# A change to a kernel

A Trainium2 kernel in raw Bass. Each change is traced through the code before it is run; then its result is given, and at the end why.

## The inputs

From the reference program:

~~~python
kernel_name = 'mk_hybrid_d1_jaxref_r8_fc9cd8'
~~~

The reference program's inputs, by name, type and shape:

~~~text
L0_attn_a_x: float32 [1, 1024, 256]
L0_attn_a_wq: float32 [2048, 256]
L0_attn_a_wk: float32 [512, 256]
L0_attn_a_wv: float32 [512, 256]
L0_attn_a_wo: float32 [256, 2048]
L0_attn_b_in_proj_w: float32 [1156, 256]
L0_attn_b_conv_w: float32 [640, 4]
L0_attn_b_conv_b: float32 [640]
L0_attn_b_dt_bias: float32 [4]
L0_attn_b_A_log: float32 [4]
L0_attn_b_D: float32 [4]
L0_attn_b_norm_w: float32 [512]
L0_attn_b_out_proj_w: float32 [256, 512]
L0_ffn_gate_w: float32 [8, 256]
L0_ffn_w_up: float32 [704, 256]
L0_ffn_w_gate: float32 [704, 256]
L0_ffn_w_down: float32 [256, 704]
L0_ffn_up_A: float32 [8, 16, 256]
L0_ffn_up_B: float32 [8, 704, 16]
L0_ffn_gate_A: float32 [8, 16, 256]
L0_ffn_gate_B: float32 [8, 704, 16]
L0_ffn_down_A: float32 [8, 16, 704]
L0_ffn_down_B: float32 [8, 256, 16]
~~~

## The kernel

This version passes the check below. Parts that the changes do not touch are left out, as marked.

~~~python
from contextlib import ExitStack
import numpy as np
import concourse.bass as bass
from concourse import mybir
F32 = mybir.dt.float32
F32R = mybir.dt.float32r
BF16 = mybir.dt.bfloat16
U16 = mybir.dt.uint16
U32 = mybir.dt.uint32
ALU = mybir.AluOpType
ACT = mybir.ActivationFunctionType
AX = mybir.AxisListType
P = 128
T = 1024
NT = T // P
D = 256
KB = D // P
# ... lines 18 to 47 left out
INNER, NH, STATE, CONV = 512, 4, 64, 4
CB = 6
INP_COLS = INNER + INNER + 2 * P
C_ID, C_AFTER, C_UPTO, C_ONES = (P * i for i in range(4))
# ... lines 52 to 55 left out
PR_CS = PR_GW + KB * EXPERTS
CS_LO, CS_RA, CS_RB, CS_LA, CS_LB = (PR_CS + n for n in (0, 1, 5, 9, 17))
PR_END = PR_CS + 25
# ... lines 59 to 63 left out
FB_DA = FB_DN + D
FB = FB_DA + ER
F_DB = F_BLK + HB * FB
F_END = F_DB + D
F_CUTS = [0] + [F_BLK + b * FB for b in range(HB + 1)] + [F_END]
M_IN, M_OUT = 0, KB * INP_COLS
M_END = M_OUT + NH * D
M_CUTS = [0, 2 * KB * P, 6 * KB * P, M_OUT, M_END]
def build(nc, ins, out, phases=4):
    ctx = ExitStack()
    with ctx:
# ... lines 75 to 82 left out
        def at(name, shape, dt, offset):
            return nc.alloc_sbuf_tensor_at(name, shape, dt, offset=offset)
# ... lines 85 to 89 left out
        par = keep("params", [P, PR_END], F32)
        x = keep("x_resid", [P, NT, D], F32)
# ... lines 92 to 104 left out
        A_W = A_PR + -(-(3 * NB_Q * KBLK * 4) // 32) * 32 + 1056
        A_Q = A_W + 32768
        A_O = A_Q + 16384
# ... lines 108 to 114 left out
        ones = cf[:, C_ONES:C_ONES + P]
        PS = ctx.enter_context(nc.psum_tensor("psum", [P, 8, 512], F32))
        def bank(i):
            return PS[:, i, :]
        xT = at("xT_hl", [P, 2, KB, T], F32R, A_X)
        xn_in_xT = at("xn", [P, 2, KB, T], F32, A_X)
        def f32(ap):
            return ap.bitcast(F32)
# ... lines 123 to 137 left out
        def layer_norm(x_ready, xt_free, banks, banks_free):
            turn = ln_turns.pop(0)
            def xn(t):
                h, i = divmod(t, HT)
                return xn_in_xT[:, i // KB, i % KB, HALF * h:HALF * h + D]
# ... lines 143 to 151 left out
            def veps_dve(e, h):
                need(e, "aggr", HT * (h + 1))
                e.tensor_scalar(veps[:, HT * h:HT * h + HT], mv[:, HT * h:HT * h + HT, 1], LN_EPS, None,
                                ALU.add).then_inc(LN["veps"], 1)
# ... lines 156 to 160 left out
            def norm_dve(e, h):
                xt_free(e, h)
                need(e, "rstd", h + 1)
                for t in range(HT * h, HT * h + HT):
                    e.tensor_scalar(xn(t), x[:, t, :], mv[:, t, 0:1], rstd[:, t:t + 1],
                                    ALU.subtract, ALU.mult).then_inc(LN["xn"], 1)
# ... lines 167 to 195 left out
        def attention():
# ... lines 197 to 201 left out
            qT = at("qT", [P, T, GROUP], F32, A_Q)
# ... lines 203 to 206 left out
            wo_hl = at("wo_hl", [P, 2, 2, GROUP, D], F32R, A_WO)
# ... lines 208 to 269 left out
            def sync(e):
                for n, name in enumerate(loads):
# ... lines 272 to 277 left out
                    if n == 3:
                        e.dma_start(cb_bits[:, :], ins["cb"]).then_inc(s_cb, 16)
                        e.dma_start(par[:, :], ins["par"]).then_inc(s_par, 16)
# ... lines 281 to 299 left out
            def pe(e):
# ... lines 301 to 386 left out
                def project(n):
# ... lines 388 to 392 left out
                    for h in range(GROUP):
                        m = three(e, bank(7)[:, 0:D], lambda w: oT_hl[:, w, h, t * P:(t + 1) * P],
# ... lines 395 to 415 left out
            def act(e):
# ... lines 417 to 433 left out
                def exps(u):
# ... lines 435 to 438 left out
                    for n in range(parts):
                        m = e.activation(p[:, n, :], p[:, n, :], ACT.Exp, bias=NEGM[0:rows, u % 4, n:n + 1],
# ... lines 441 to 454 left out
                e.activation(gw_hl[:, 0:GW_PARTS // 2], par[:, PR_GW:PR_CS], ACT.Copy).then_inc(s_gwh, 1)
# ... lines 456 to 482 left out
            def dve(e):
# ... lines 484 to 507 left out
                def row_max(u):
# ... lines 509 to 518 left out
                    e.tensor_tensor(masked, bank(u % 2)[0:rows, 0:n].rearrange("p (n k) -> p n k", n=parts),
                                    (cb[0:rows, B_M0:B_M1] if j == 0 else cb[0:rows, B_M1:B_END])
                                    .rearrange("p (n k) -> p n k", n=parts), ALU.add).then_inc(s_mask, 1)
# ... lines 522 to 524 left out
                    e.tensor_reduce(NEGM[0:rows, u % 4, 0:parts], masked, AX.X, ALU.max, negate=True).then_inc(s_max, 1)
# ... lines 526 to 534 left out
                e.tensor_tensor(gw_hl[:, GW_PARTS // 2:GW_PARTS], par[:, PR_GW:PR_CS], f32(gw_hl[:, 0:GW_PARTS // 2]),
# ... lines 536 to 546 left out
                def add(n):
# ... lines 548 to 550 left out
                    e.tensor_tensor(x[:, n % NT, :], bank(7)[:, 0:D], x[:, n % NT, :], ALU.add).then_inc(s_add, 1)
                for i in range(STEPS):
# ... lines 553 to 558 left out
                    if i in y_tile:
                        add(y_tile[i])
# ... lines 561 to 568 left out
            def pool(e):
# ... lines 570 to 578 left out
                def normalise(u):
# ... lines 580 to 582 left out
                    if units[u][1] == 0:
                        e.tensor_tensor(p, p, spread(r, P), ALU.mult).then_inc(s_nrm, 1)
# ... lines 585 to 589 left out
                    e.tensor_tensor(wide, p[:, :, SINK:KBLK], spread(r, KB_WIN), ALU.mult)
                    e.tensor_tensor(z[:, :, 0:SINK], p[:, :, 0:SINK], spread(r, SINK), ALU.mult).then_inc(s_nrm, 1)
# ... lines 592 to 629 left out
        assert A_V + 2 * F_END * 4 <= A_W and A_W + F_END * 4 <= A_Q
        F_EVENTS = dict(lg=2, lgt=2, lgr=2, lgc=2, m8=NT, ix=NT, ixf=2, hot=4, mt=1, mtT=1, gm=1, dg=1, nm=1, nmc=1, ex=SLOTS, sum=1,
                        rs=1, wt=1, wb=4, wbc=4, u=4, uhi=4, ulo=4, mk=4, mk0=2, mk1=4, um_dve=4, um_pool=12,
                        da=2, dd0=4, dd=2, dh=2, dl=2, y=2, add=4)
        F_EVENTS |= {n: 2 * HB for n in "a b d sil0 sil1 t0 t1 ch0 ch1 mix mxh mxl".split()} | dict(chh=4 * HB, chl=4 * HB)
        FS = {n: sem(f"ffn_{n}") for n in F_EVENTS}
        def ffn(tag, first, before):
            um_hl = at(f"{tag}_um", [P, 2, SLOTS, 2, 2, HALF], F32R, A_Q)
            wb = at(f"{tag}_wb", [P, SLOTS, T], F32, A_Q + 32768)
            mT = at(f"{tag}_mT", [P, 3, T], BF16, A_Q + 40960)
            hot = at(f"{tag}_hot", [P, SLOTS, NT, P], BF16, A_Q + 47104)
            U_CH = A_Q + 51200
# ... lines 642 to 712 left out
            def top(e, h):
# ... lines 714 to 723 left out
                if h:
                    e.tensor_reduce(MT, m8[:, :, 0:2].rearrange("p t k -> p k t"), AX.X, ALU.max).then_inc(FS["mt"], 1)
# ... lines 726 to 770 left out
            def pe(e):
# ... lines 772 to 791 left out
                e.matmul(bank(7)[:, P:P + 2], ones[0:2, :], DG, start=True, stop=True).then_inc(FS["nm"], 1)
                lora_a(e, 1, (1,))
                need(e, "ex", SLOTS)
                e.matmul(bank(7)[:, P + 2:P + 4], ones, SUM, start=True, stop=True).then_inc(FS["sum"], 1)
# ... lines 796 to 809 left out
                def down(i):
# ... lines 811 to 819 left out
                    if b == HB - 1:
                        m.then_inc(FS["da"], 1)
                    if h == 1 and b == 0:
                        need(e, "add", 2)
                    need(e, "mxl", i + 1)
                    for t in range(HT):
                        m = three(e, bank(4 + t // 2)[:, (t % 2) * D:(t % 2 + 1) * D],
                                  lambda w: mix_hl[:, i % 2, w, t * P:(t + 1) * P],
                                  lambda w: blk(w, b, FB_DN, D),
                                  b == 0 and t % 2 == 0, False, skip_group_check=True)
                    m.then_inc(FS["d"], 1)
                def lora_down(h):
                    weights(e, [NPIECE - 1])
                    need(e, "dl", h + 1)
                    for t in range(HT):
                        m = three(e, bank(4 + t // 2)[:, (t % 2) * D:(t % 2 + 1) * D],
                                  lambda w: d_hl[:, w, t * P:(t + 1) * P], lambda w: w_hl[:, w, F_DB:F_DB + D],
# ... lines 837 to 854 left out
            def act(e):
# ... lines 856 to 878 left out
                for s in range(SLOTS):
                    e.activation(EX[:, s, :], m8[:, :, s], ACT.Exp, bias=NM[:, s:s + 1],
                                 accum_out=SUM[:, s:s + 1]).then_inc(FS["ex"], 1)
                def silu(i, s):
                    need(e, "ab"[s], i + 1)
                    if i >= 1:
                        need(e, f"t{s}", i)
                    e.activation(sil[:, s, :], bank(i % 2), ACT.Silu).then_inc(FS[f"sil{s}"], 1)
# ... lines 887 to 890 left out
                for h in range(2):
                    silu(0, h)
# ... lines 893 to 908 left out
                for i in range(N + 1):
                    if i == HB + 2:
                        lora_hi(0)
                    if 1 <= i < N:
                        silu(i, 0)
                    if i >= 2:
                        silu(i - 1, 1)
# ... lines 916 to 925 left out
            def dve(e):
# ... lines 927 to 936 left out
                def a_lo(h):
                    for which in range(2):
                        need(e, "uhi", 2 * h + which + 1)
                        e.scalar_tensor_tensor(out=us_hl[:, h, which, LO, :], in0=bank(4 + which), scalar=ALPHA,
                                               in1=f32(us_hl[:, h, which, HI, :]), op0=ALU.mult,
# ... lines 942 to 947 left out
                def gated(i, s):
# ... lines 949 to 951 left out
                    e.tensor_tensor(tt[:, s, :], bank(2 + i % 2), sil[:, s, :], ALU.mult).then_inc(FS[f"t{s}"], 1)
# ... lines 953 to 962 left out
                for which in range(2):
                    for w in (HI, LO):
                        e.tensor_tensor(um_hl[:, 0, 0, which, w, :], f32(us_hl[:, 0, which, w, :]),
                                        mT[:, 0, half(0)], ALU.mult).then_inc(FS["um_dve"], 1)
                top(e, 1)
                need(e, "mtT", 1)
                e.tensor_reduce(GM, bank(7)[0:2, 0:P], AX.X, ALU.max, negate=True).then_inc(FS["gm"], 1)
                need(e, "gm", 1)
                e.tensor_scalar(DG, ident[0:2, 0:2], GM, None, ALU.mult).then_inc(FS["dg"], 1)
# ... lines 972 to 978 left out
                e.tensor_tensor(WT, EX, spread(RS, NT), ALU.mult).then_inc(FS["wt"], 1)
# ... lines 980 to 983 left out
                def slot(i, s):
# ... lines 985 to 993 left out
                    e.tensor_tensor(ch[:, i % 2, s, :], tt[:, s, :], wb[:, s, half(h)], ALU.mult).then_inc(FS[f"ch{s}"], 1)
# ... lines 995 to 1002 left out
                def lora_mask(h):
                    need(e, "da", h + 1)
# ... lines 1005 to 1007 left out
                    for s in range(SLOTS):
                        e.scalar_tensor_tensor(out=dd[:, s, :], in0=bank(6 + s), scalar=ALPHA, in1=mT[:, s, half(h)],
                                               op0=ALU.mult, op1=ALU.mult).then_inc(FS["dd0"], 1)
                    need(e, "dd0", 2 * (h + 1))
                    e.tensor_tensor(dd[:, 2, :], dd[:, 0, :], dd[:, 1, :], ALU.add).then_inc(FS["dd"], 1)
                    need(e, "dh", h + 1)
                    e.tensor_tensor(d_hl[:, LO, :], dd[:, 2, :], f32(d_hl[:, HI, :]), ALU.subtract).then_inc(FS["dl"], 1)
                def add(h):
                    need(e, "y", h + 1)
                    for b in range(2):
                        t = HT * h + 2 * b
                        e.tensor_tensor(x[:, t:t + 2, :], bank(4 + b).rearrange("p (t n) -> p t n", t=2),
                                        x[:, t:t + 2, :], ALU.add).then_inc(FS["add"], 1)
                for i in range(N + 1):
# ... lines 1022 to 1025 left out
                    if i == HB + 2:
                        add(0)
# ... lines 1028 to 1043 left out
                add(1)
            def pool(e):
# ... lines 1046 to 1049 left out
                def masked(h, s):
                    for which in range(2):
                        for w in (HI, LO):
                            e.tensor_tensor(um_hl[:, h, s, which, w, :], f32(us_hl[:, h, which, w, :]),
                                            mT[:, (0, 2)[s], half(h)], ALU.mult).then_inc(FS["um_pool"], 1)
# ... lines 1055 to 1062 left out
                for i in range(N):
# ... lines 1064 to 1073 left out
                    e.tensor_tensor(mix[:, i % 2, :], ch[:, i % 2, 0, :], ch[:, i % 2, 1, :], ALU.add).then_inc(FS["mix"], 1)
# ... lines 1075 to 1079 left out
            phase.update(sync=sync, pe=pe, act=act, dve=dve, pool=pool, split0=split0,
# ... lines 1081 to 1083 left out
                         x_ready=lambda e, t: need(e, "add", t // 2 + 1),
                         xt_free=lambda e, h: need(e, "a", HB * (h + 1)),
                         free=lambda e: need(e, "add", 4),
                         banks_free=lambda e: need(e, "t1", N - 1),
                         um0_done=lambda e: need(e, "b", HB), um1_done=lambda e: need(e, "b", N),
                         tt_done=lambda e: need(e, "ch1", N), base_done=lambda e: need(e, "t1", N))
            return phase
        def mixer(before):
            GAP = A_V + 2 * F_END * 4
            m_raw = at("ssd_w_raw", [P, M_END], F32, A_Q)
            W0 = 2 * KB * P
            assert M_CUTS[1] == W0 and M_CUTS[2] - M_CUTS[1] == M_CUTS[3] - M_CUTS[2] == 2 * W0
            w0 = [at(f"ssd_w0_{n}", [P, W0], F32R, o)[:, :] for n, o in (("hi", A_Q + 14336), ("lo", A_Q + 73728))]
            wz_hl = at("ssd_w_z_hl", [P, 2, 2 * W0], F32R, A_Q + 16384)
            wc_hl = at("ssd_w_conv_hl", [P, 2, 2 * W0], F32R, A_Q + 24576)
            w_out = [at(f"ssd_w_out_{n}", [P, NH * D], F32R, o)[:, :] for n, o in (("hi", GAP), ("lo", A_Q + 75776))]
            assert 4 * M_END <= 14336
            sd = at("ssd_small", [P, 13 * 32], F32, GAP + 4096)
            assert GAP + 4096 + 13 * 128 <= A_W
            zs = at("silu_z", [P, NH, T], F32, A_W + 8192)
            dt_in = at("dt_in", [P, T], F32, A_W + 24576)
            cb_pre = at("conv_cb", [P, T], F32, A_W + 28672)
            xs = at("xs", [P, NH, T], F32, A_Q + 32768)
            xsD = at("xs_D", [P, NH, T], F32, A_Q + 49152)
            bcT = at("bcT", [P, 2, T], F32, A_Q + 65536)
            halo = small[:, 0:CB * (CONV - 1)].rearrange("p (b k) -> p b k", b=CB)
            parts = small[:, 64:64 + CB * (CONV - 1)].rearrange("p (b k) -> p b k", b=CB)
            carry = small[:, 32:32 + CB * (CONV - 1)].rearrange("p (b k) -> p b k", b=CB)
            V, AV, E1, U1, L1, D1, Z1, N1, R1, SP, DT, DA, RL = (sd[:, 32 * i:32 * i + 32] for i in range(13))
            AN, VE, RI = sm[:, 0:4], sm[:, 8:16], sm[:, 16:24]
            slots = ([A_Q + 2048 * i for i in range(7)] + [A_Q + 16384 + 2048 * i for i in range(8)]
                     + [A_W + 2048 * i for i in range(4)] + [A_W + 24576, A_W + 26624, A_W + 28672])
            def pair(name, dt=F32):
                return [at(f"{name}{n}", [P, NH, P], dt, slots.pop(0))[:, :, :] for n in range(2)]
            slots = slots[2:4] + slots[6:]
            a_rep = at("a_repeated", [P, P], F32, A_Q)[:, :]
            cm = at("cumsum_hl", [P, P], F32R, A_Q + 512)[:, :]
# ... lines 1121 to 1126 stand in the diff
            g2 = [at(f"gated_sq{n}", [P, NH, P], F32, slots.pop(0))[:, :, :] for n in range(2)]
            g_hi = at("g_hi", [P, NH, P], F32R, slots.pop(0))[:, :, :]
            g_lo = at("g_lo", [P, NH, P], F32R, slots.pop(0))[:, :, :]
            st_t = at("state_decayed", [P, NH, P], F32, A_W + 30720)[:, :, :]
            assert not slots
            btok = at("b_tok", [P, 2, P], F32, A_Q + 80384)
            assert A_Q + 81408 <= 229344
            TAPS = CONV - 1
            SUMMED = NT - 2
            dst = lambda b: cb_pre[:, :] if b == 0 else xs[:, b - 2, :]
            names = ("xda cs cm rhs mb sel gs da raw wh wl bcz ip tap ipz part carry join cv sl xd dt dt_dve dt_pool dt_act de L G xt X xdd wt ce Y St st1 st y g ghi glo g2 ss "
                     "ve ri O fin bt").split()
            S = {n: sem(f"ssd_{n}") for n in names}
            ln = layer_norm(before["x_ready"], before["xt_free"], ((0, 2), (1, 3)),
                            lambda e, h: before["banks_free"](e) if h == 0 else e.wait_ge(S["ipz"], 5))
            phase = {"next": {}}
            upto = cf[:, C_UPTO:C_UPTO + P]
            DT_DONE = 11
            NB = CB + NH
            order = ([(b, 0) for b in (0, 1, 6, 7, 8, 9, 2, 3, 4, 5)]
                     + [(b, 1) for b in (1, 0, 2, 3, 4, 5, 6, 7, 8, 9)])
            IN_BANK = [0, 2, 1, 3, 6, 1, 2, 4, 5, 0, 6, 1, 3, 2, 4, 5, 6, 7, 6, 7]
            is_conv = lambda b: b != 1 and b < CB
            convs = [n for n, (b, h) in enumerate(order) if is_conv(b)]
            others = [n for n, (b, h) in enumerate(order) if not is_conv(b)]
            NC = len(convs)
            CONV_RUNS = ((0,), (1,), (2, 3), (4,), (5,), (6, 7), (8, 9))
            def cv_at(i, tap):
                done = 0
                for run in CONV_RUNS:
                    if i in run:
                        return done + (tap - 1) * len(run) + run.index(i) + 1
                    done += TAPS * len(run)
            def cv_count(i):
                return cv_at(i - 1, TAPS)
# ... lines 1162 to 1180 left out
            def w_hi_out(e):
                for h in range(NH):
                    o = M_OUT + h * D
                    m = e.activation(w_out[HI][:, h * D:(h + 1) * D], m_raw[:, o:o + D], ACT.Copy,
                                     scale=par[:, PR_NW + h:PR_NW + h + 1])
                m.then_inc(S["wh"], 1)
            def w_lo_out(e):
                e.wait_ge(S["wh"], W_ORDER.index("out") + 1)
                for h in range(NH):
                    o = M_OUT + h * D
                    m = e.scalar_tensor_tensor(out=w_out[LO][:, h * D:(h + 1) * D], in0=m_raw[:, o:o + D],
                                               scalar=par[:, PR_NW + h:PR_NW + h + 1],
                                               in1=f32(w_out[HI][:, h * D:(h + 1) * D]), op0=ALU.mult, op1=ALU.subtract)
# ... lines 1194 to 1223 left out
                    in_proj(e, n)
            def half(h):
                return slice(HALF * h, HALF * h + HALF)
            def tile(c):
                return slice(P * c, P * c + P)
            def sync(e):
                before["um0_done"](e)
                for n in range(4):
                    e.dma_start(m_raw[:, piece(n)], ins["ssd"][:, piece(n)]).then_inc(S["raw"], 16)
            def pe(e):
                for n in range(4, 7):
                    in_proj(e, n)
                before["free"](e)
                in_proj(e, 7)
                ln["tr"](e, 1)
                in_proj(e, 8)
                in_proj(e, 9)
                ln["ready"](e, 1)
                for n in range(10, 12):
                    in_proj(e, n)
                bank_taken(e, 10)
                for t in range(NT):
                    m = e.transpose(bank(7)[:, t * NH:(t + 1) * NH], dt_in[0:NH, t * P:(t + 1) * P], ident[0:NH, 0:NH])
                m.then_inc(S["dt"], 1)
                for n in range(12, 16):
                    in_proj(e, n)
                e.wait_ge(S["dt_pool"], DT_DONE)
                e.matmul(bank(0)[:, 0:P], a_rep, upto, start=True, stop=True)
                e.matmul(bank(0)[:, P:P + NT * NH], ones, a_rep[:, 0:NT * NH], start=True, stop=True).then_inc(S["cs"], 1)
                for n in range(16, 2 * NB):
                    in_proj(e, n)
                def keep_busy(n):
                    for _ in range(n):
                        e.matmul(bank(6), identb, cb[:, 0:512], start=True, stop=True)
                def decays(c):
# ... lines 1259 to 1265 stand in the diff
                        e.wait_ge(S["ce"], c)
                    rows = rhs_cs.rearrange("p h l -> p (h l)")
                    e.matmul(bank(0), sel[:, c % 2, :], rows, start=True, stop=False)
                    e.matmul(bank(0), identb, mask_b.rearrange("p h l -> p (h l)"), start=False, stop=True)
                    e.matmul(bank(1), sel[0:2 * NT * NH, c % 2, :], rows[0:2 * NT * NH, :], start=True,
                             stop=True).then_inc(S["de"], 1)
                    if c == 0:
                        e.wait_ge(S["cv"], cv_count(8))
                        e.wait_ge(S["sl"], NC // 2)
                        e.wait_ge(S["bcz"], 1)
                    else:
                        e.wait_ge(S["bt"], c)
                    e.matmul(bank(2)[:, 0:P], bcT[:, 0, tile(c)], bcT[:, 1, tile(c)], start=True, stop=True)
                    e.transpose(bank(2)[:, P:2 * P], bcT[:, 0, tile(c)], ident).then_inc(S["G"], 1)
                    if c:
                        e.wait_ge(S["X"], c)
                    for h in range(NH):
                        m = e.transpose(bank(3)[:, tile(h)], xs[:, h, tile(c)], ident)
                    m.then_inc(S["xt"], 1)
                    if c == 0:
                        e.wait_ge(S["ipz"], len(others))
                        keep_busy(10)
                        e.wait_ge(S["cv"], cv_count(NC))
                def outputs(c):
                    e.wait_ge(S["ce"], c + 1)
                    if c:
                        e.wait_ge(S["st"], c)
                        e.wait_ge(S["y"], c)
                    e.wait_ge(S["X"], c + 1)
                    for h in range(NH):
                        m = e.matmul(bank(4)[:, tile(h)], xd[c % 2][:, h, :], wt[c % 2][:, h, :], start=h == 0,
                                     stop=c == 0 and h == NH - 1, skip_group_check=True)
                    if c:
                        for h in range(NH):
                            m = e.matmul(bank(4)[:, tile(h)], st[c % 2][:, h, :], ce[c % 2][:, h, :], start=False,
                                         stop=h == NH - 1, skip_group_check=True)
                    m.then_inc(S["Y"], 1)
                    if c < NT - 1:
                        e.wait_ge(S["xdd"], c + 1)
                        e.wait_ge(S["bt"], c + 1)
                        e.matmul(bank(5), btok[:, c % 2, :], xdd[c % 2].rearrange("p h l -> p (h l)"),
                                 start=True, stop=True).then_inc(S["St"], 1)
                def project(c):
                    if c == 0:
                        e.wait_ge(S["wl"], W_ORDER.index("out") + 1)
# ... lines 1311 to 1320 stand in the diff
                    for h in range(NH):
                        m = three(e, bank(6 + c % 2)[:, 0:D], lambda w: (g_hi, g_lo)[w][:, h, :],
                                  lambda w: w_out[w][:, h * D:(h + 1) * D], h == 0, h == NH - 1)
                    m.then_inc(S["O"], 1)
                for i in range(NT + 3):
                    if i < NT:
                        decays(i)
                    if i >= 3:
                        project(i - 3)
                    if i == NT + 1:
                        early(phase, "tr0", e)
                    if 1 <= i <= NT:
                        outputs(i - 1)
                for stage in ("logits0", "lora_a0", "logits_tr0", "base_x0"):
                    early(phase, stage, e)
            def act(e):
                def last_tap(n):
                    b, h = order[n]
                    e.wait_ge(S["ip"], n + 1)
                    if n == 0:
                        before["tt_done"](e)
                    if h == 0:
                        e.activation(halo[:, b, :], bank(IN_BANK[n])[:, HALF - TAPS:HALF], ACT.Copy)
                    tap = PR_CW + CONV * b + CONV - 1
                    e.activation(dst(b)[:, half(h)], bank(IN_BANK[n]), ACT.Identity, scale=par[:, tap:tap + 1],
                                 bias=par[:, PR_CB + b:PR_CB + b + 1]).then_inc(S["tap"], 1)
                def dt_copy(n):
                    b, h = order[n]
                    e.wait_ge(S["ip"], n + 1)
                    e.activation(dt_in[0:NH, half(h)], bank(IN_BANK[n])[0:NH, :], ACT.Copy).then_inc(S["ipz"], 1)
                def silu_z(n):
                    b, h = order[n]
                    e.wait_ge(S["ip"], n + 1)
                    e.activation(zs[:, b - CB, half(h)], bank(IN_BANK[n]), ACT.Silu).then_inc(S["ipz"], 1)
                def silu(i):
                    b, h = order[convs[i]]
                    e.wait_ge(S["cv"], cv_count(i + 1))
                    if h:
                        e.wait_ge(S["join"], CONVS.index(b) + 1)
                    if b == 0:
                        e.wait_ge(S["bcz"], 1)
                        for n, rows in enumerate((slice(STATE, P), slice(0, STATE))):
                            m = e.activation(bcT[0:STATE, n, half(h)], cb_pre[rows, half(h)], ACT.Silu)
                        m.then_inc(S["sl"], 1)
                        return
                    e.activation(dst(b)[:, half(h)], dst(b)[:, half(h)], ACT.Silu).then_inc(S["sl"], 1)
                last_tap(0)
                dt_copy(1)
                for n in range(2, 6):
                    silu_z(n)
                last_tap(6)
                last_tap(7)
                ln["hi"](e, 1)
                silu(0)
                last_tap(8)
                last_tap(9)
                silu(1)
                dt_copy(10)
                e.activation(AN, par[:, PR_AL:PR_AL + NH], ACT.Exp).then_inc(S["dt_act"], 1)
                last_tap(11)
                e.wait_ge(S["dt_dve"], 2)
                e.activation(E1, AV, ACT.Exp, scale=-1.0).then_inc(S["dt_act"], 1)
                last_tap(12)
                e.wait_ge(S["dt_pool"], 2)
                e.activation(L1, U1, ACT.Ln).then_inc(S["dt_act"], 1)
                last_tap(13)
                last_tap(14)
                silu(2)
                silu_z(16)
                silu(3)
                silu_z(17)
                silu(4)
# ... lines 1393 to 1402 stand in the diff
                        e.wait_ge(S["de"], c + 1)
                        if c >= 2:
                            e.wait_ge(S["xdd"], c - 1)
                            e.wait_ge(S["ce"], c - 1)
                        e.activation(Lm[c % 2].rearrange("p h l -> p (h l)"), bank(0), ACT.Exp).then_inc(S["L"], 1)
                        e.wait_ge(S["G"], c + 1)
                        if c >= 2:
                            e.wait_ge(S["St"], c - 1)
                        e.activation(btok[:, c % 2, :], bank(2)[:, P:2 * P], ACT.Copy).then_inc(S["bt"], 1)
                        e.activation(bank(1), bank(1), ACT.Exp).then_inc(S["L"], 1)
                        e.wait_ge(S["xt"], c + 1)
                        if c >= 2:
                            e.wait_ge(S["Y"], c - 1)
                        if c == 0:
                            e.wait_ge(S["dt_pool"], DT_DONE)
                        for h in range(NH):
                            m = e.activation(xd[c % 2][:, h, :], bank(3)[:, tile(h)], ACT.Copy,
                                             scale=DT[:, c * NH + h:c * NH + h + 1])
                        m.then_inc(S["X"], 1)
                    if 2 <= i <= NT - 1:
                        c = i - 1
                        e.wait_ge(S["st"], c)
                        for h in range(NH):
# ... lines 1426 to 1434 stand in the diff
                                     scale=par[:, PR_D + NH - 1:PR_D + NH]).then_inc(S["xda"], 1)
                    if i >= 2:
                        c = i - 2
                        e.wait_ge(S["g"], c + 1)
                        if c:
                            e.wait_ge(S["O"], c)
                        e.activation(g_hi, gy[c % 2], ACT.Copy).then_inc(S["ghi"], 1)
                        if c >= 2:
                            e.wait_ge(S["ss"], c - 1)
                        e.activation(g2[c % 2], gy[c % 2], ACT.Square).then_inc(S["g2"], 1)
                early(phase, "hi0", e)
            def dve(e):
                ln["stats"](e, *range(HT, NT))
                ln["veps"](e, 1)
                def conv(*run):
                    for n, d in enumerate(range(1, CONV)):
                        for i in run:
                            b, h = order[convs[i]]
                            src = bank(IN_BANK[convs[i]])
                            out = dst(b)[:, half(h)]
                            tap = par[:, PR_CW + CONV * b + CONV - 1 - d:PR_CW + CONV * b + CONV - d]
                            e.wait_ge(S["tap"], i + 1)
                            if n:
                                e.wait_ge(S["cv"], cv_at(i, n))
                            e.scalar_tensor_tensor(out=out[:, d:HALF], in0=src[:, 0:HALF - d], scalar=tap,
                                                   in1=out[:, d:HALF], op0=ALU.mult, op1=ALU.add).then_inc(S["cv"], 1)
                conv(0)
                ln["norm"](e, 1)
                conv(1)
                ln["lo"](e, 1)
                conv(2, 3)
                e.wait_ge(S["dt"], 1)
                e.tensor_tensor(t3(V), t3(bank(7)[:, 0:NT * NH]), repeat(par[:, PR_DTB:PR_DTB + NH], NT),
                                ALU.add).then_inc(S["dt_dve"], 1)
                e.wait_ge(S["dt_dve"], 1)
                e.scalar_tensor_tensor(out=AV, in0=V, scalar=-1.0, in1=V, op0=ALU.mult,
                                       op1=ALU.max).then_inc(S["dt_dve"], 1)
                conv(4)
# ... lines 1473 to 1490 stand in the diff
                    if i >= 4:
                        c = i - 4
                        e.wait_ge(S["O"], c + 1)
# ... lines 1494 to 1501 stand in the diff
                        e.wait_ge(S["bt"], c + 1)
                        e.wait_ge(S["L"], 2 * c + 1)
                        e.tensor_tensor(wt[c % 2], repeat(bank(2)[:, 0:P], NH), Lm[c % 2], ALU.mult).then_inc(S["wt"], 1)
                        e.wait_ge(S["L"], 2 * c + 2)
                        e.tensor_tensor(ce[c % 2], bank(1).rearrange("p (h l) -> p h l", h=NH),
                                        repeat(bcT[:, 1, tile(c)], NH), ALU.mult).then_inc(S["ce"], 1)
                    if 2 <= i < NT + 2:
# ... lines 1509 to 1514 stand in the diff
                        if c < NT - 1:
                            e.wait_ge(S["St"], c + 1)
                            add = bank(5).rearrange("p (h l) -> p h l", h=NH)
                            if c:
                                e.wait_ge(S["st1"], c)
                                e.wait_ge(S["Y"], c)
                                e.tensor_tensor(new, add, st_t, ALU.add).then_inc(S["st"], 1)
                            else:
                                e.tensor_copy(new, add).then_inc(S["st"], 1)
                        e.wait_ge(S["Y"], c + 1)
                        if c >= 2:
                            e.wait_ge(S["glo"], c - 1)
                            e.wait_ge(S["g2"], c - 1)
                        e.wait_ge(S["xd"], (NH - 1) * (1 if c < HT else 2))
                        e.wait_ge(S["xda"], 1 if c < HT else 2)
                        e.tensor_tensor(gy[c % 2], bank(4).rearrange("p (h l) -> p h l", h=NH), xsD[:, :, tile(c)],
                                        ALU.add).then_inc(S["y"], 1)
                    if i == NT + 3:
                        early(phase, "logits_copy0", e)
                    if i >= 4:
                        c = i - 4
                        e.wait_ge(S["ri"], c + 1)
                        e.scalar_tensor_tensor(out=x[:, c, :], in0=bank(6 + c % 2)[:, 0:D], scalar=RI[:, c:c + 1],
                                               in1=x[:, c, :], op0=ALU.mult, op1=ALU.add).then_inc(S["fin"], 1)
                        early(phase, "stats", e, c)
                        if c == HT - 1:
                            early(phase, "veps0", e)
                    if i == NT:
                        early(phase, "norm0", e)
                    if i == NT + 1:
                        early(phase, "lo0", e)
            t3 = lambda a: a.rearrange("p (t h) -> p t h", h=NH)
            def pool(e):
                before["free"](e)
                e.memset(bcT[:, :, :], 0.0).then_inc(S["bcz"], 1)
                ln["rstd"](e, 1)
                for i, b in enumerate(CONVS):
                    e.wait_ge(S["tap"], i + 1)
                    tap = lambda k: par[:, PR_CW + CONV * b + k:PR_CW + CONV * b + k + 1]
                    e.tensor_scalar(carry[:, b, :], halo[:, b, :], tap(0), None, ALU.mult)
                    e.tensor_scalar(parts[:, b, 0:2], halo[:, b, 1:3], tap(1), None, ALU.mult)
                    e.tensor_scalar(parts[:, b, 2:3], halo[:, b, 2:3], tap(2), None, ALU.mult).then_inc(S["part"], 1)
                    e.wait_ge(S["part"], 2 * i + 1)
                    e.tensor_tensor(carry[:, b, 0:2], carry[:, b, 0:2], parts[:, b, 0:2], ALU.add).then_inc(S["part"], 1)
                    e.wait_ge(S["part"], 2 * i + 2)
                    e.tensor_tensor(carry[:, b, 0:1], carry[:, b, 0:1], parts[:, b, 2:3], ALU.add).then_inc(S["carry"], 1)
                def make_xd(i):
# ... lines 1562 to 1564 left out
                    e.tensor_scalar(xsD[:, n, half(h)], xs[:, n, half(h)], par[:, PR_D + n:PR_D + n + 1], None,
                                    ALU.mult).then_inc(S["xd"], 1)
                done = [0]
                def step(i):
                    i.then_inc(S["dt_pool"], 1)
                    done[0] += 1
                    e.wait_ge(S["dt_pool"], done[0])
                def join(i):
                    b, h = order[convs[NC // 2 + i]]
                    out = dst(b)[:, HALF:HALF + TAPS]
                    e.wait_ge(S["cv"], cv_count(NC // 2 + i + 1))
                    e.wait_ge(S["carry"], i + 1)
                    e.tensor_tensor(out, out, carry[:, b, :], ALU.add).then_inc(S["join"], 1)
                e.wait_ge(S["dt_dve"], 2)
                step(e.tensor_scalar(RL, V, 0.0, None, ALU.max))
                e.wait_ge(S["dt_act"], 2)
                step(e.tensor_scalar(U1, E1, 1.0, None, ALU.add))
                step(e.tensor_scalar(D1, U1, -1.0, None, ALU.add))
                step(e.tensor_scalar(Z1, D1, 0.0, None, ALU.is_equal))
                step(e.tensor_tensor(N1, D1, Z1, ALU.add))
                step(e.tensor_scalar(AN, AN, -1.0, None, ALU.mult))
                e.wait_ge(S["dt_dve"], 3)
                step(e.tensor_tensor(SP, R1, E1, ALU.mult))
                e.wait_ge(S["dt_act"], 3)
                step(e.tensor_tensor(N1, L1, Z1, ALU.add))
                step(e.tensor_tensor(SP, N1, SP, ALU.mult))
                step(e.tensor_tensor(DT, SP, RL, ALU.add))
                e.wait_ge(S["wl"], len(W_ORDER))
                wide = [P, 4, NT, NH]
                step(e.tensor_tensor(a_rep.rearrange("p (q t h) -> p q t h", q=4, h=NH),
                                     DT.rearrange("p (o t h) -> p o t h", o=1, h=NH).broadcast_to(wide),
                                     AN.rearrange("p (o u h) -> p o u h", o=1, u=1).broadcast_to(wide), ALU.mult))
                e.wait_ge(S["ip"], 12)
                e.tensor_scalar(mask_b, repeat(upto, NH), -1.0, -MASKED, ALU.add, ALU.mult).then_inc(S["mb"], 1)
                join(0)
                e.wait_ge(S["cm"], 2)
                for h in range(NH):
# ... lines 1602 to 1607 stand in the diff
                    join(i + 1)
                for i in range(NT + 4):
                    if i == NT:
                        early(phase, "rstd0", e)
                    if i >= 4:
                        c = i - 4
                        e.wait_ge(S["ve"], c + 1)
# ... lines 1615 to 1620 stand in the diff
                            e.wait_ge(S["St"], c - 1)
                        e.tensor_tensor(xdd[c % 2], xd[c % 2], Lm[c % 2][:, :, P - 1:P].broadcast_to([P, NH, P]),
                                        ALU.mult).then_inc(S["xdd"], 1)
                    if c < NH - 1:
                        make_xd(NC // 2 + 1 + c)
                    if 1 <= i <= NT:
# ... lines 1627 to 1639 stand in the diff
            def banks_free2(e):
                e.wait_ge(S["ce"], NT)
                e.wait_ge(S["bt"], NT)
                e.wait_ge(S["y"], NT)
            phase.update(early_stages(ln))
            phase.update(w_hi0=w_hi0, w_lo0=w_lo0, w_hi_out=w_hi_out, w_lo_out=w_lo_out, w_hi_in=w_hi_in,
                         w_lo_z=w_lo_z, w_lo_conv=w_lo_conv, in_proj0=in_proj0, in_proj_z0=in_proj_z0)
            phase.update(sync=sync, pe=pe, act=act, dve=dve, pool=pool, spare=5, banks_free=banks_free,
                         banks_free2=banks_free2, us_free=lambda e: e.wait_ge(S["y"], NT),
                         x_ready=lambda e, t: e.wait_ge(S["fin"], t + 1),
                         xt_free=lambda e, h: e.wait_ge(S["ip"], 2 * NB),
                         free=lambda e: e.wait_ge(S["fin"], NT))
            return phase
        att = attention()
        chain = [att]
        if phases >= 2:
            chain.append(ffn("f0", True, chain[-1]))
        if phases >= 3:
            chain.append(mixer(chain[-1]))
        if phases >= 4:
            chain.append(ffn("f1", False, chain[-1]))
        for front, behind in zip(chain, chain[1:]):
            front["next"].update(behind)
        block = ctx.enter_context(nc.Block())
        @block.sync
        def _(e):
            for h in range(2):
                rows = ins["x"][HALF * h:HALF * h + HALF, :].rearrange("(t p) d -> p t d", p=P)
                e.dma_start(x[:, HT * h:HT * h + HT, :], rows).then_inc(s_x[h], 16)
                if h == 0:
                    e.dma_start(cf, ins["cf"]).then_inc(s_cf, 16)
            for ph in chain:
                ph["sync"](e)
            last = chain[-1]
            for t in range(0, NT, 2):
# ... lines 1675 to 1701 left out
def constants():
    r, c = np.arange(P)[:, None], np.arange(P)[None, :]
    cf = np.concatenate([r == c, r > c, r <= c, np.ones((P, P))], 1)
# ... lines 1705 to 1721 left out
def pack(i):
# ... lines 1723 to 1745 left out
    par = [cw.reshape(CB, P, CONV).transpose(1, 0, 2), cbias.reshape(CB, P).T,
# ... lines 1747 to 1749 left out
    return {
        "x": a["attn_a_x"].reshape(T, D), "cf": cf, "cb": cb,
        "par": np.concatenate([flat(np.ascontiguousarray(p)) for p in par], 1),
# ... lines 1753 to 1758 left out
def kernel(**inputs):
# ... lines 1760 to 1765 left out
    out = nc.dram_tensor("out_x", (T, D), F32, kind="ExternalOutput").ap()
    build(nc, ins, out)
    r = run_bass_kernel_spmd(nc, [arrays], core_ids=[0])
    return r.results[0]["out_x"].reshape(1, T, D)
~~~

## The check

Each version is built for the chip and then run in the instruction-level simulator with its race detector on. The run must end, and the outputs must be finite and agree with the reference within bounds. A version can fail by a data race, a semaphore race, a deadlock, NaN or inf, wrong values, a read of memory that it has not written, or a refusal by the build. The simulator fills memory that was never written with NaN and refuses most reads of bytes that still belong to an earlier tile.

## Change 1, to the kernel above

~~~diff
--- before.py
+++ after.py
@@ -1121,6 +1121,7 @@
             rhs_cs = at("cumsum_rhs", [P, NH, P], F32R, A_Q + 1024)[:, :, :]
             sel = at("cumsum_sel", [P, 2, P], F32R, A_Q + 3072)
             mask_b = at("mask_bf16", [P, NH, P], BF16, A_Q + 73728)[:, :, :]
+            g2s = at("gated_sq_sum", [P, 2, P], F32, A_Q + 74752)
             Lm, xd, xdd, wt = (pair(n) for n in ("decay", "x_dt", "x_dt_decay", "w_mix"))
             CONVS = [0] + list(range(2, CB))
             ce, st, gy = (pair(n) for n in ("c_exp", "state", "gated"))
@@ -1259,7 +1260,6 @@
                     e.wait_ge(S["sel"], c + 1)
                     if c == 0:
                         e.wait_ge(S["rhs"], 1)
-                        e.wait_ge(S["da"], 1)
                         e.wait_ge(S["mb"], 1)
                         e.wait_ge(S["cv"], cv_count(6))
                     else:
@@ -1311,10 +1311,11 @@
                     if c >= 2:
                         e.wait_ge(S["fin"], c - 1)
                     folded = c < SUMMED
-                    e.wait_ge(S["gs"] if folded else S["g2"], 2 * (c + 1) if folded else c + 1)
+                    e.wait_ge(S["gs" if folded else "g2"], c + 1)
                     heads = 1 if folded else NH
                     for h in range(heads):
-                        m = e.matmul(bank(6 + c % 2)[:, D:D + 1], g2[c % 2][:, h, :], ones[:, 0:1], start=h == 0,
+                        squares = g2s[:, c % 2, :] if folded else g2[c % 2][:, h, :]
+                        m = e.matmul(bank(6 + c % 2)[:, D:D + 1], squares, ones[:, 0:1], start=h == 0,
                                      stop=h == heads - 1)
                     m.then_inc(S["ss"], 1)
                     e.wait_ge(S["glo"], c + 1)
@@ -1393,10 +1394,10 @@
                 silu_z(18)
                 last_tap(15)
                 silu_z(19)
-                silu(5)
-                silu(6)
-                e.wait_ge(S["cm"], 2)
-                e.activation(DA, bank(0)[:, P:P + NT * NH], ACT.Exp).then_inc(S["da"], 1)
+                for i in range(NC // 2, NC):
+                    silu(i)
+                e.wait_ge(S["cm"], 3)
+                e.activation(DA, DA, ACT.Exp).then_inc(S["da"], 1)
                 for i in range(NT + 2):
                     c = i
                     if c < NT:
@@ -1426,9 +1427,6 @@
                             m = e.activation(st_t[:, h, :], st[c % 2][:, h, :], ACT.Copy,
                                              scale=DA[:, c * NH + h:c * NH + h + 1])
                         m.then_inc(S["st1"], 1)
-                    if i == 0:
-                        for n in range(7, NC):
-                            silu(n)
                     if i in (0, HT - 1):
                         h = i // (HT - 1)
                         e.activation(xsD[:, NH - 1, half(h)], xs[:, NH - 1, half(h)], ACT.Copy,
@@ -1473,18 +1471,12 @@
                 e.wait_ge(S["dt_pool"], 5)
                 e.reciprocal(R1, N1).then_inc(S["dt_dve"], 1)
                 conv(5)
-                def select(c):
-                    if c >= 2:
-                        e.wait_ge(S["de"], c - 1)
-                    e.tensor_scalar(sel[:, c % 2, :], f32(cm), par[:, CS_LA + c:CS_LA + c + 1],
-                                    par[:, CS_LB + c:CS_LB + c + 1], ALU.mult, ALU.add).then_inc(S["sel"], 1)
                 e.wait_ge(S["cs"], 1)
                 e.tensor_copy(cm, bank(0)[:, 0:P]).then_inc(S["cm"], 1)
                 e.wait_ge(S["cm"], 1)
                 e.scalar_tensor_tensor(out=cm, in0=f32(cm), scalar=par[:, CS_LO:CS_LO + 1], in1=bank(0)[:, 0:P],
                                        op0=ALU.mult, op1=ALU.add).then_inc(S["cm"], 1)
-                e.wait_ge(S["cm"], 2)
-                select(0)
+                e.tensor_copy(DA, bank(0)[:, P:P + NT * NH]).then_inc(S["cm"], 1)
                 conv(6, 7)
                 conv(8, 9)
                 for i in range(NT + 4):
@@ -1494,8 +1486,6 @@
                         e.tensor_scalar(VE[:, c:c + 1], bank(6 + c % 2)[:, D:D + 1], 1.0 / INNER, 1e-5, ALU.mult,
                                         ALU.add).then_inc(S["ve"], 1)
                     c = i
-                    if c + 1 < NT:
-                        select(c + 1)
                     if c < NT:
                         if c >= 2:
                             e.wait_ge(S["Y"], c - 1)
@@ -1509,6 +1499,12 @@
                         c = i - 2
                         e.wait_ge(S["ghi"], c + 1)
                         e.tensor_tensor(g_lo, gy[c % 2], f32(g_hi), ALU.subtract).then_inc(S["glo"], 1)
+                        if c < SUMMED:
+                            e.wait_ge(S["g2"], c + 1)
+                            if c >= 2:
+                                e.wait_ge(S["ss"], c - 1)
+                            e.tensor_reduce(g2s[:, c % 2, :], g2[c % 2].rearrange("p h l -> p l h"), AX.X,
+                                            ALU.add).then_inc(S["gs"], 1)
                     if 1 <= i <= NT:
                         c = i - 1
                         new = st[(c + 1) % 2]
@@ -1602,6 +1598,12 @@
                     m = e.tensor_scalar(rhs_cs[:, h, :], f32(cm), par[:, CS_RA + h:CS_RA + h + 1],
                                         par[:, CS_RB + h:CS_RB + h + 1], ALU.mult, ALU.add)
                 m.then_inc(S["rhs"], 1)
+                def select(c):
+                    if c >= 2:
+                        e.wait_ge(S["de"], c - 1)
+                    e.tensor_scalar(sel[:, c % 2, :], f32(cm), par[:, CS_LA + c:CS_LA + c + 1],
+                                    par[:, CS_LB + c:CS_LB + c + 1], ALU.mult, ALU.add).then_inc(S["sel"], 1)
+                select(0)
                 join(1)
                 for i in range(1, NH):
                     make_xd(i)
@@ -1615,6 +1617,7 @@
                         e.tensor_tensor(RI[:, c:c + 1], VE[:, c:c + 1], minus_half[:, 0:1], ALU.pow).then_inc(S["ri"], 1)
                     c = i
                     if c < NT - 1:
+                        select(c + 1)
                         e.wait_ge(S["X"], c + 1)
                         e.wait_ge(S["L"], 2 * c + 1)
                         if c >= 2:
@@ -1627,13 +1630,6 @@
                         c = i - 1
                         e.wait_ge(S["y"], c + 1)
                         e.tensor_tensor(gy[c % 2], gy[c % 2], zs[:, :, tile(c)], ALU.mult).then_inc(S["g"], 1)
-                    if 2 <= i < SUMMED + 2:
-                        c = i - 2
-                        e.wait_ge(S["g2"], c + 1)
-                        q = g2[c % 2]
-                        e.tensor_tensor(q[:, 0:2, :], q[:, 0:2, :], q[:, 2:4, :], ALU.add).then_inc(S["gs"], 1)
-                        e.wait_ge(S["gs"], 2 * c + 1)
-                        e.tensor_tensor(q[:, 0, :], q[:, 0, :], q[:, 1, :], ALU.add).then_inc(S["gs"], 1)
             def banks_free(e):
                 e.wait_ge(S["L"], 2 * NT)
                 e.wait_ge(S["st"], NT - 1)
~~~

### Trace

1. The diff, hunk by hunk:
   - New `g2s`, [P,2,P] F32 at A_Q+74752.
   - PE `decays(0)` loses `e.wait_ge(S["da"], 1)`.
   - PE `project` waits `gs` >= c+1 and reads `g2s[:, c % 2, :]` for c < 6.
   - ACT runs silu(5..9) before its loop, waits `cm` >= 3, and applies Exp to DA in place instead of reading bank(0).
   - ACT loses silu(7..9) at i == 0.
   - DVE loses `select(0)` and gains `tensor_copy(DA, bank(0)[:, P:P+32])`, which makes `cm` 3.
   - DVE loses `select(c + 1)` in its loop.
   - DVE gains a reduce of g2 into g2s, incrementing `gs`.
   - Pool gains `select(0)` after rhs and `select(c + 1)` at c < 7.
   - Pool loses the two folding adds and their `gs` increments.

2. Space of `g2s`: it occupies 74752 to 75776 past A_Q. `mask_b` is 4*128*2 = 1024 bytes, 73728 to 74752. `w_out` low starts at 75776. The only mixer overlap is `w0` low, 73728 to 75776. Its last use is the in_proj of blocks 0 and 1, n = 10 and 11. The first g2s write follows g2, which follows g, Y and decays(0), all behind those matmuls in PE program order. PE matmuls complete in program order by the Trainium skill's TensorE page. The overlap is closed.

3. Does the next ffn take g2s bytes too soon? The last read is project(5) at PE i = 8. `outputs(7)` follows it in the same trip and gives Y 8, and `us_free` waits for y 8, which needs Y 8. Which other early stages touch these bytes is left out. Nothing printed shows a clash.

4. The `gs` count: one increment per c, for c = 0..5. project(0) waits 1, project(3) waits 4, project(5) waits 6. project(6) and project(7) take g2 7 and 8. Counts match, and only DVE increments.

5. Buffer reuse: at c = 2 DVE waits `ss` >= 1, so project(0) has read g2s slot 0. ACT rewrites g2 slot 0 at c = 2 after `ss` >= 1. That increment follows `gs` >= 1, which is the completion of DVE's read. At c = 5 the waits are ss 4 on both. Closed. The reduce reads and writes SBUF F32 along X, which is legal for VectorE.

6. Could DVE's new wait cycle? At DVE i = 7, c = 5, it needs g2 6 and ss 4. ss 4 comes from project(3) at PE i = 6, which needs gs 4 and glo 4 from DVE i = 5, and sel 7 for decays(6). Pool issues select(6) at i = 5. g2 6 is ACT i = 7, needing g 6 from Pool i = 6 and O 5 from PE i = 7, whose decays(7) needs select(7) from Pool i = 6. Pool i = 6 waits ve 3 from DVE i = 6. No trip points forward to itself.

7. `select` on Pool: select(0) gives sel 1, and loop trips 0 to 6 give sel 2 to 8. select(2) waits de >= 1, so decays(0) has read slot 0; select(7) waits de 6. It reads `cm` after Pool's `cm` >= 2. The operands are all SBUF, so GpSimd may take them. Closed.

8. ACT's moved silus: silu(9) needs cv_count(10) = 30 and join 5. The convs run before DVE's loop and need only tap 10, from `last_tap(15)` earlier on ACT. Pool's joins 2 to 4 run before its loop. Part of `make_xd` is left out; the printed dependencies run backward to silus that are already issued. No cycle appears.

9. What protected bank(0)? Before decays(0), PE puts the cumulative sums into bank(0) columns 0..127 and the totals into columns 128..159. DVE now reads both parts:
   - `e.tensor_copy(cm, bank(0)[:, 0:P])`, cm 1.
   - `scalar_tensor_tensor` with in1 bank(0), cm 2.
   - `e.tensor_copy(DA, bank(0)[:, P:P + NT * NH])`, cm 3.

   decays(0) then writes `e.matmul(bank(0), sel..., rows, start=True...)` over all 512 columns. Does PE wait for cm 3?

10. PE's waits there, one at a time:
    - `sel` >= 1: Pool's select(0), behind Pool's `cm` >= 2.
    - `rhs` >= 1: behind the same `cm` >= 2.
    - `mb` >= 1: Pool, before the cm wait.
    - `cv` >= cv_count(6): the runs (0),(1),(2,3),(4),(5) give 3+3+6+3+3 = 18. DVE reaches 18 at conv(5), which stands before `e.wait_ge(S["cs"], 1)` and so before all three bank(0) reads.

    None of the four implies cm 3. The cv_count(8) wait would imply it, since conv(6,7) follows the copy, but it stands after both bank(0) matmuls.

11. Could an in_proj between cs and decays(0) carry the order? n = 16..19 use banks 6, 7, 6, 7. Their former users end with ipz or the dt read. On ACT, silu_z(17) and silu_z(18) stand behind silu(3) and silu(4), at cv 12 and 15. ACT's `cm` >= 3 stands after silu(9), and before `decays(0)` only `da` passes it on; no printed wait reads `da` any more. `bank_taken` is partly left out; the uses it guards are those banks, none tied to cm 3.

12. The interleaving: DVE completes cm 2. Pool computes four rhs operations and select(0), and PE may then write bank(0) while DVE's DA copy is still unfinished. The likely timing favours DVE, since its copy is short and comes next, but no semaphore states it. The PSUM page of the Trainium skill says that a TensorE write and a VectorE read in one bank and quadrant at once are a collision whatever the columns, and here the columns overlap too.

13. Remaining: DA is written by DVE before ACT's `cm` >= 3, then exponentiated in place and used as scale many ACT instructions later, so no unwritten read appears. Steps 2 to 8 closed. The removed `da` wait leaves a read of bank(0) and an overwrite of it unordered at decays(0), on every schedule as a matter of ordering. The forecast is a data race there; the remaining doubt is whether favourable timing hides it from the detector.

Verdict before the run: it fails with a data race (chance of passing: 24 in 100).

### Result

The version failed with a data race.

~~~text
PsumBankConflict: PSUM bank conflict (core 0): PE WRITE(psum) and the earlier DVE READ(psum) both use PSUM bank 0, partitions 0-31, and nothing orders them: the earlier instruction is DVE instruction #583 and engine PE is only synchronized with DVE instructions through #582.
Prior Instruction I-6469 : DVE TensorCopy out=[dt.float32@ssd_small_101_set+352:[[416, 128], [1, 32]]] in=[dt.float32@psum_set+128:[[4096, 128], [1, 32]]]  update:S[ssd_cm]++1
Current Instruction I-2720 :  PE Matmult wait:S[ssd_cv]>=18 out=[dt.float32@psum_set:[[4096, 128], [1, 512]]] in=[dt.float32r@cumsum_rhs_110_set:[[512, 128], [1, 512]], dt.float32r@cumsum_sel_111_set:[[256, 128], [1, 128]]] start_tensor_calc=True stop_tensor_calc=False tile_size=(128, 128) tile_position=(0, 0) 
~~~

## Trying a fix

Steps 9, 10 and 12 found this fault. DVE #583 (I-6469) is the `DA` copy that makes `cm` 3; #582 is the `cm` 2 operation. PE's I-2720, with `cv` >= 18, is the first bank(0) matmul of `decays(0)`. PE must wait for `cm` 3.

~~~diff
--- before.py
+++ after.py
@@ -1261,4 +1261,5 @@
                     if c == 0:
                         e.wait_ge(S["rhs"], 1)
+                        e.wait_ge(S["cm"], 3)
                         e.wait_ge(S["mb"], 1)
                         e.wait_ge(S["cv"], cv_count(6))
~~~

Only DVE increments `cm`, and its third increment completes the last read of the sums in bank(0), so the wait orders all three reads before `decays(0)` overwrites the bank. The copy needs only `cs` 1, issued earlier on PE, so no cycle arises. `g2s`, the moved silus and Pool's selects traced clean. The doubt left is a second fault hidden behind this one, perhaps in a left-out early stage. Chance of passing: 88 in 100.

The patched version passed the check.

The pass confirms that waiting for `cm` 3 orders DVE's bank(0) reads before `decays(0)`; the patched version was not run on a chip. The patch cures the fault, keeps the change, and gives up only the overlap of that copy with the matmul. One correction: "The copy needs only `cs` 1" is false, since DVE also passes conv(5) and `cm` 1 first. No cycle follows: PE already waits for `cv` 18.

## Why change 1 failed

In the passing kernel ACT read the totals from bank(0), and PE waited for `da` before overwriting that bank. The change moved the read to DVE and dropped that wait without putting one on the copy in its place. The rule is in the message and on the Trainium skill's PSUM page: accesses of two engines to one bank and quadrant must be ordered. By that page an overlap on a chip raises PSUM_COLLISION, and the colliding reader mostly gets wrong data.

The trace in hindsight. The forecast was right, for the right cause. Steps 9 and 10 decided it and hold. The message settles step 13's doubt about the detector.

Step 13 did pass too lightly over DA: it closed ACT's Exp and the later scale reads by distance ("many ACT instructions later"), although the removed `da` wait had also ordered them through PE and `de`. The conclusion still stands if ACT's `X` 1 covers its earlier Exp, since `st` >= 1 before the first scale read traces back through `St` and `xdd` to `X` 1. The patched version keeps this indirect order and passed. Step 8's claim that the convs "need only tap 10" is too narrow: on DVE, conv(6, 7) and conv(8, 9) also stand behind the waits for `dt_pool` 5, `cs` 1 and `cm` 1. Its finding of no cycle is unharmed, since no printed path from those waits leads back to the moved silus. Steps 3, 8 and 11 leaned partly on left-out lines: other early stages, `make_xd` and `bank_taken`.

To carry over. When a PSUM read moves to another engine and the old reader's wait is removed, check that the bank's next writer is ordered, by its own wait or through a chain of others, after the completion of the new last read, not just after an earlier count of the same semaphore. Check also what else the removed wait ordered.
